# A change to a kernel

A Trainium2 kernel in raw Bass. Each change is traced through the code before it is run; then its result is given, and at the end why.

## The inputs

From the reference program:

~~~python
kernel_name = 'mk_decoder_postln_d2_seqx_r8_8e0897'
~~~

The reference program's inputs, by name, type and shape:

~~~text
x: float32 [4, 256, 256]
ctx_512: float32 [4, 512, 64]
L0_attn_Wq: float32 [256, 256]
L0_attn_Wk: float32 [256, 256]
L0_attn_Wv: float32 [256, 256]
L0_attn_Wo: float32 [256, 256]
L0_xattn_Wq: float32 [2048, 256]
L0_xattn_w_kc_q: float32 [16, 128, 192]
L0_xattn_w_kc_kv: float32 [16, 128, 64]
L0_xattn_W_qr: float32 [16, 192, 64]
L0_xattn_W_kr: float32 [16, 64, 64]
L0_xattn_Wo: float32 [256, 2048]
L0_ffn_gate_w: float32 [8, 256]
L0_ffn_w13: float32 [8, 512, 256]
L0_ffn_w2: float32 [8, 256, 256]
L0_ffn_sw1: float32 [256, 256]
L0_ffn_sw2: float32 [256, 256]
L0_ffn_sw3: float32 [256, 256]
L0_ffn_expert_bias: float32 [8]
L1_attn_w_qkv: float32 [768, 256]
L1_attn_q_norm_w: float32 [256]
L1_attn_k_norm_w: float32 [256]
L1_attn_w_o: float32 [256, 256]
L1_xattn_Wq: float32 [2048, 256]
L1_xattn_w_kc_q: float32 [16, 128, 192]
L1_xattn_w_kc_kv: float32 [16, 128, 64]
L1_xattn_W_qr: float32 [16, 192, 64]
L1_xattn_W_kr: float32 [16, 64, 64]
L1_xattn_Wo: float32 [256, 2048]
L1_ffn_gate_w: float32 [32, 256]
L1_ffn_Wg: float32 [32, 256, 96]
L1_ffn_Wu: float32 [32, 256, 96]
L1_ffn_Wd: float32 [32, 96, 256]
L1_ffn_cWg: float32 [16, 256, 128]
L1_ffn_cWu: float32 [16, 256, 128]
L1_ffn_cWd: float32 [16, 128, 256]
~~~

## The kernel

This version passes the check below. Parts that the changes do not touch are left out, as marked.

~~~python
from contextlib import ExitStack
import numpy as np
import concourse.bass as bass
from concourse import mybir
F32 = mybir.dt.float32
F32R = mybir.dt.float32r
BF16 = mybir.dt.bfloat16
I32 = mybir.dt.int32
U32 = mybir.dt.uint32
ALU = mybir.AluOpType
ACT = mybir.ActivationFunctionType
AX = mybir.AxisListType
# ... lines 13 to 26 left out
CAP = B * S
DUMMY = E1 * CAP // P
# ... lines 29 to 35 left out
def program(nc, a, out):
    ctx = ExitStack()
    with ctx:
        rounded_buffers = {}
        def rat(kb, n):
            if (kb, n) not in rounded_buffers:
                with nc.sbuf_tensor(f"below_rounded{len(rounded_buffers)}", [P, int(kb * 256)], F32), \
                        nc.sbuf_tensor(f"rounded_at_{int(kb * 1024)}_{n}", [P, n], F32R) as t:
                    rounded_buffers[kb, n] = t[:, :]
            return rounded_buffers[kb, n]
        with nc.sbuf_tensor("mem", [P, 53120], F32) as mem:
            pass
        ps = [ctx.enter_context(nc.psum_tensor(f"ps{i}", [P, 512], F32)) for i in range(8)]
        def sem(name):
            return ctx.enter_context(nc.semaphore(name))
        def at(kb, n, dt=F32, pattern=None, **k):
            words = n if dt != BF16 else n // 2
            v = mem[:, int(kb * 256):int(kb * 256) + words]
            v = v if dt == F32 else v.bitcast(dt)
            return v.rearrange(pattern, **k) if pattern else v
# ... lines 56 to 62 left out
        KH, KL = ([rat(kb + 2 * b, L) for b in range(B)] for kb in (32, 192))
        QS = [rat(40 + 2 * h, B * S // 2) for h in range(H)]
        PW = at(72, NPAIR * D, pattern="p (g n) -> p g n", g=NPAIR)
        PR = [at(kb, L) for kb in (80, 82, 84, 86, 200, 202)]
        SB = [[1, 2, 7], [0, 1, 2, 7]]
        CT = [at(kb, NPAIR * B * S, pattern="p (g s) -> p g s", g=NPAIR) for kb in (136, 136)]
# ... lines 69 to 136 left out
        vT = at(56, DC * B * S, pattern="p (c s) -> p c s", c=DC)
        oT0 = at(64, DC * B * S, pattern="p (c s) -> p c s", c=DC)
        A0 = [at(80 + 2 * i, DC * D, pattern="p (m f) -> p m f", m=DC) for i in range(2)]
        AT0 = [at(84 + 2 * i, DC * D, pattern="p (c e) -> p c e", c=DC) for i in range(2)]
        a0nm, a0sum, a0rec = (col(2 * B).rearrange("p (b m) -> p b m", m=2) for _ in range(3))
        SC0 = float(1.0 / np.sqrt(8))
        wq_0 = at(128, H * D, pattern="p (h d) -> p h d", h=H)
        kcqa_0 = at(144, H * K, pattern="p (h k) -> p h k", h=H)
        kcqb_0 = at(152, H * K, pattern="p (h k) -> p h k", h=H)
        wqr_0 = at(160, NPAIR * DQ, pattern="p (g q) -> p g q", g=NPAIR)
        wkr_0 = at(166, NPAIR * DK, pattern="p (g d) -> p g d", g=NPAIR)
        kckv_0 = at(168, H * DK, pattern="p (h d) -> p h d", h=H)
        wo_0 = at(40, H * D, pattern="p (h n) -> p h n", h=H)
        NW = at(180, DC * H * DK, pattern="p (c n) -> p c n", c=DC)
        T1a = at(88, H * DK, pattern="p (h d) -> p h d", h=H)
        T1b = at(92, H * DK, pattern="p (h d) -> p h d", h=H)
        T2 = at(96, H * DK, pattern="p (h d) -> p h d", h=H)
        T2T = at(80, NPAIR * K, pattern="p (g k) -> p g k", g=NPAIR)
        NWT = at(56, NPAIR * D, pattern="p (g n) -> p g n", g=NPAIR)
        kvraw = at(192, B * KC * DK, pattern="p (n d) -> p n d", d=DK)
# ... lines 157 to 167 stand in the diff
        mrow = at(40, 2 * E0 * B * S, BF16, "p (m s) -> p m s", m=2 * E0)
        q8 = at(72, 2 * NT * D, BF16, "p (s t d) -> p s t d", s=4, t=4)
        qT8 = at(94, 2 * DC * B * S, BF16, "p (s c t) -> p s c t", s=4, c=DC)
        shT = at(86, 2 * B * S, pattern="p (m s) -> p m s", m=2)
        QM = [at(160 + 16 * i, E0 * DC * 512, BF16, "p (e c s) -> p e c s", e=E0, c=DC) for i in range(2)]
        HM = [at(kb, E0 * DC * 512, BF16, "p (e c s) -> p e c s", e=E0, c=DC) for kb in (136, 160, 176, 104)]
        sw2T = at(192, 2 * D, pattern="p (c n) -> p c n", c=2)
        sw1T = at(200, DC * HID, pattern="p (c n) -> p c n", c=DC)
        sw3T = at(202, DC * HID, pattern="p (c n) -> p c n", c=DC)
        sg0 = [at(194, 512), at(196, 512)]
        sh0 = [at(194 + i, D) for i in range(4)]
        gate0, gate1 = col(DC * E0).rearrange("p (c e) -> p c e", c=DC), col(DC * E1).rearrange("p (c e) -> p c e", c=DC)
        iota, bias0 = col(E1), col(E0)
        blkP = [col(16) for _ in range(2)]
        limita = [col(3 * 16).rearrange("p (v b) -> p v b", v=3) for _ in range(2)]
        limitw = [ps[0][:, 48 * i:48 * i + 48].rearrange("p (v b) -> p v b", v=3) for i in range(2)]
        limit_of = col(3)
        score0, choice0 = (col(NT * E0).rearrange("p (t e) -> p t e", e=E0) for _ in range(2))
        max0 = col(NT * 8).rearrange("p (t e) -> p t e", e=8)
        idx0 = col(NT * 8).bitcast(U32).rearrange("p (t e) -> p t e", e=8)
# ... lines 188 to 194 left out
        wo1 = [at(kb, 2 * D, pattern="p (c n) -> p c n", c=2) for kb in (134, 202)]
# ... lines 196 to 198 left out
        SQ, SK = ([rat(kb + 8 * i, 4 * D) for i in range(2)] for kb in (144, 148))
        qS, kS = ([rat(kb + 8 * b, 8 * S).rearrange("p (c s) -> p c s", c=8) for b in range(B)] for kb in (40, 72))
        V1 = [rat(104 + 2 * t, 2 * D).rearrange("p (h v d) -> p h v d", h=NH1, v=2) for t in range(NT)]
        junk, rb = at(138, 512), at(136, 512)
        qh, ra, qk1 = ([at(kb + 2 * i, 512) for i in range(2)] for kb in (120, 124, 140))
        pr1 = [at(120 + 2 * i, 512) for i in range(5)]
        PTh, PTl = ([rat(kb, 512) for kb in kbs] for kbs in ((130, 132, 136), (138, 140, 142)))
# ... lines 206 to 220 left out
        slots = nc.dram_tensor("slots", ((DUMMY + 1) * P, ROW), F32).ap()
# ... lines 222 to 230 left out
        sg1, ab1 = (at(kb, 2 * 256, pattern="p (i n) -> p i n", i=2) for kb in (35, 37))
# ... lines 232 to 236 left out
        lg1, score1, rw1, rank1 = (at(kb, NT * E1, pattern="p (t e) -> p t e", e=E1) for kb in (47, 48, 49, 60))
        hot1, prod1 = (at(kb, NT * K1 * E1, pattern="p (t j e) -> p t j e", j=K1, e=E1) for kb in (50, 54))
# ... lines 239 to 247 left out
        R = [at(kb, NT * D, pattern="p (t d) -> p t d", t=NT) for kb in (48, 56)]
# ... lines 249 to 267 left out
        def _(sp):
# ... lines 269 to 275 left out
            load(sp, "kv", kvraw, a["kv"])
            load(sp, "kv", kvtab, a["kvtab"])
            load(sp, "a0o", wo0, a["a0_wo"])
            for dst, name in ((wqr_0, "x0_wqr"), (wkr_0, "x0_wkr"), (kcqa_0, "x0_kcqa"),
                              (kcqb_0[0:64], "x0_kcqb"), (wq_0, "x0_wq")):
                load(sp, "x0fold", dst, a[name])
            load(sp, "x0proj", kckv_0, a["x0_kckv"])
            load(sp, "route", gate0, a["f0_gate"])
            load(sp, "route", gate1, a["f1_gate"])
            load(sp, "route", iota, a["iota"])
            load(sp, "route", bias0, a["f0_bias"])
            load(sp, "route", cst, a["f1_cst"])
            for k in range(NW8):
                if k >= 3:
                    sp.wait_ge(q_c, k - 2)
                if k == 4:
                    sp.wait_ge(a0_s, B)
                    load(sp, "x0proj", wo_0, a["x0_wo"])
                if k == EARLY8:
                    sp.wait_ge(ld["route"], 80)
                    sp.dma_start(blocks_of(sums[0])[:, NT:NT + 1, :], empty_row[:, 0:D].unsqueeze(1)).then_inc(s_fill, 16)
# ... lines 297 to 303 stand in the diff
            load(sp, "sw", sw3T, a["f0_sw3"])
            load(sp, "sw", sw2T, a["f0_sw2"])
            load(sp, "a1n", nw1, a["a1_norm"])
            sp.wait_ge(f_wt_ev, NW8 // 2)
            sp.wait_ge(f_wt, NW8 // 2)
            sp.wait_ge(f_up, 4)
            load(sp, "a1tab", rope1, a["a1_rope"])
            load(sp, "a1tab", mask1, a["a1_mask"])
            load(sp, "a1w", wqkv, a["a1_wqkv"])
            for i in range(2):
                load(sp, "a1w", wo1[i], a["a1_wo"][:, 2 * i:2 * i + 2, :])
            sp.wait_ge(o_ready, 3 * NT)
            for dst, name in ((kckv_1, "x1_kckv"), (wo_1, "x1_wo")):
                load(sp, "x1proj", dst, a[name])
            sp.wait_ge(a1_qp, NT)
            for dst, name in ((wqr_1, "x1_wqr"), (wkr_1, "x1_wkr")):
                load(sp, "x1fold", dst, a[name])
            sp.wait_ge(o_ready, 4 * NT)
            for dst, name in ((wq_1, "x1_wq"), (kcq_1, "x1_kcq")):
                load(sp, "x1q", dst, a[name])
            load(sp, "x1tab", qtab, a["x1_tab"])
# ... lines 325 to 338 left out
            for i in range(TILES):
# ... lines 340 to 343 left out
                row = sp.value_load(where[0:1, 2, i:i + 1], min_val=0, max_val=DUMMY * P)
# ... lines 345 to 355 left out
        def _(pe):
# ... lines 357 to 359 left out
            def output_and_layernorm(n, product, router=None):
# ... lines 361 to 365 left out
                        pe.wait_ge(xT_ready, g - 1)
                    for c in range(DC):
                        mm = pe.transpose(ps[4 + t % 2][:, c * P:(c + 1) * P], X[:, t, c * P:(c + 1) * P], ident)
                    mm.then_inc(xTp_ready, 1)
                def logits(t):
                    dst, gate, done, per = router
                    pe.wait_ge(xT_ready, NT * n + t + 1)
                    if t == 0:
                        pe.wait_ge(ld["route"], 80)
                    for c in range(DC):
                        mm = pe.matmul(dst(t), XT[:, c, t * P:(t + 1) * P], gate[:, c, :],
                                       start=c == 0, stop=c == DC - 1)
                    if (t + 1) % per == 0:
                        mm.then_inc(done, 1)
                for t in range(NT):
                    g = NT * n + t
                    if g >= 2:
                        pe.wait_ge(y_added, g - 1)
                    product(t, ps[2 + t % 2][:, 0:D]).then_inc(o_ready, 1)
                    if t >= 2 and not last:
                        transposes(t - 2)
# ... lines 387 to 394 stand in the diff
                    for t in range(NT - 2, NT + 1):
                        if t < NT:
                            transposes(t)
                        if router:
                            logits(t - 1)
            def channel_attention():
                pe.wait_ge(ld["xT"], 16)
                pe.wait_ge(ld["a0qk"], 16)
                for t in range(NT):
                    if t >= 2:
                        pe.wait_ge(a0_qk_ev, t - 1)
                    for c in range(DC):
                        mm = pe.matmul(ps[t % 2][:, :], XT[:, c, t * P:(t + 1) * P], wqk[:, c, :],
                                       start=c == 0, stop=c == DC - 1)
                    mm.then_inc(a0_qk, 1)
                pe.wait_ge(ld["a0v"], 16)
                for k in range(4):
                    m, h = k // 2, k % 2
                    if k >= 2:
                        pe.wait_ge(a0_v_ev, k - 1)
# ... lines 415 to 532 left out
                    k = half * NPAIR + p
                    if p >= 3:
                        pe.wait_ge(x_qlo, k - 2)
                    elif half == 1:
                        pe.wait_ge(x_exp, UNITS // 2)
                    for c in range(DC):
                        mm = pe.matmul(ps[SB[0][k % 3]][:, :], NW[:, c, p * P:(p + 1) * P],
                                       XT[:, c, half * 512:(half + 1) * 512], start=c == 0, stop=c == DC - 1)
                    mm.then_inc(x_q, 1)
            def turned_probs_wait(lay, j, eng=pe):
                if lay == 0:
                    eng.wait_ge(x_tev_a, j + 1)
                elif j % 2:
                    eng.wait_ge(x_tev_d, j // 2 + 1)
                else:
                    eng.wait_ge(x_tev_a, UNITS + j // 2 + 1)
            def cross_attention(lay, first, end):
                u0, g0 = UNITS * lay, UNITS // 4 * lay
                for i in range(first, end + 8):
                    if i < end:
                        if i % (UNITS // 2) == 0:
# ... lines 554 to 560 stand in the diff
                        b, p = g // NPAIR, g % NPAIR
                        sb = SB[lay]
                        if i >= len(sb):
                            pe.wait_ge(x_exp, u0 + i + 1 - len(sb))
                        q = QS[2 * p + hh][:, (b % 2) * S + qt * P:(b % 2) * S + (qt + 1) * P]
                        pe.matmul(ps[sb[i % len(sb)]][:, :], q, KH[b], start=True, stop=False)
                        pe.matmul(ps[sb[i % len(sb)]][:, :], q, KL[b], start=False, stop=True).then_inc(x_s, 1)
                    j = i - 4
                    if first <= j < end:
                        pe.wait_ge(x_nrm, u0 + j + 1)
                        if j >= 2:
                            turned_probs_wait(lay, j - 2)
                        for k in range(KC):
                            mm = pe.transpose(ps[3 + j % 2][:, k * P:(k + 1) * P], PR[j % 6][:, k * P:(k + 1) * P], ident)
                        mm.then_inc(x_t, 1)
                    g = i // 4 - 2
                    if first <= 4 * g and i % 4 == 1:
                        b = g // NPAIR
                        turned_probs_wait(lay, 4 * g + 2)
                        turned_probs_wait(lay, 4 * g + 3)
                        if g >= 2:
                            pe.wait_ge(x_ctx, g0 + g - 1)
                        for k in range(KC):
                            for hh in range(2):
                                mm = pe.matmul(ps[5 + g % 2][64 * hh:64 * hh + 64, 0:S], KV[:, b * KC + k, 0, :],
                                               PT[g % 2][:, k, hh, :], start=k == 0, stop=k == KC - 1)
                        mm.then_inc(x_pv, 1)
            def cross_attention_out(lay):
                def product(t, bank):
                    pe.wait_ge(x_ctx, UNITS // 4 * lay + (NPAIR if t < 2 else UNITS // 4))
                    for p in range(NPAIR):
                        mm = pe.matmul(bank, CT[lay][:, p, t * P:(t + 1) * P], PW[:, p, :], start=p == 0, stop=p == NPAIR - 1)
                    return mm
                return product
            def weights_turned(f, bank, parts, copied):
                pe.wait_ge(q_d, 2 * f + 2)
                pe.wait_ge(f_wt_ev, copied)
                dst = bank[:, :].bitcast(BF16).rearrange("p (c n) -> p c n", c=DC)
                for kk in range(2):
                    for r in range(2):
                        for c in range(DC):
                            o = kk * 256 + r * P
# ... lines 603 to 609 stand in the diff
                for f in range(EARLY8 // 2, NW8 // 2):
                    weights_turned(f, ps[4 + f % 2], late8[2 * f - EARLY8:2 * f - EARLY8 + 2], f - 1)
                pe.wait_ge(f_hot, 1)
                for f in range(4 * E0):
                    j, e, h = f // (2 * E0), f // 2 % E0, f % 2
                    if f < 2:
                        pe.wait_ge(f_wt_ev, NW8 // 2)
                    if f >= 2:
                        pe.wait_ge(f_mr_ev, f - 1)
                    for t in range(4):
                        hot = hot0b[:, j, 4 * h + t, e:e + 1].to_broadcast([P, P])
                        mm = pe.matmul(ps[4 + f % 2][:, t * P:(t + 1) * P], hot, identb, start=True, stop=True)
                    mm.then_inc(f_mr, 1)
                def token_transposes(s):
                    pe.wait_ge(q_d, NW8 + 2 * s + 2)
                    if s >= 2:
                        pe.wait_ge(f_qt_ev, s - 1)
                    dst = ps[6 + s % 2][:, :].bitcast(BF16).rearrange("p (c t) -> p c t", c=DC)
                    for t in range(4):
                        for c in range(DC):
                            mm = pe.transpose(dst[:, c, t * P:(t + 1) * P], q8[:, s, t, c * P:(c + 1) * P], identb)
# ... lines 631 to 644 left out
                def hidden_transposes(s):
                    pe.wait_ge(q_d, NW8 + 8 + 2 * s + 2)
# ... lines 647 to 894 left out
                    pe.transpose(ps[4 + i % 2][:, P:2 * P], ab1[:, i % 2, I1:I1 + IC1], ident).then_inc(e_t, 1)
                def down(i):
                    pe.wait_ge(e_t_ev, i + 1)
                    if i >= 2:
                        pe.wait_ge(e_y, i - 1)
                    dst = ps[6 + i % 2][:, 0:D]
                    pe.matmul(dst, aT2[0:I1, i % 2, 0, :], mem[0:I1, bass.ds(at_large[i] + 4 * I1, D)], start=True, stop=False)
                    pe.matmul(dst, aT2[:, i % 2, 1, :], mem[:, bass.ds(at_small[i] + 4 * IC1, D)], start=False, stop=True)                      .then_inc(e_dn, 1)
                rows_turned(0)
                for n in range(TILES + 2):
                    if n + 1 < TILES:
                        rows_turned(n + 1)
                    if n < TILES:
                        gates(n)
                    if 1 <= n <= TILES:
                        acts_turned(n - 1)
                    if n >= 2:
                        down(n - 2)
            channel_attention()
            context_transposed(0)
# ... lines 915 to 921 stand in the diff
            experts_layer0()
            output_and_layernorm(2, experts_layer0_out)
            window_attention()
            output_and_layernorm(3, window_attention_out)
            fold_layer1()
            pe.wait_ge(fold_ev, FOLDS1)
            context_transposed(1)
            for half in range(2):
                queries_layer1(half)
                cross_attention(1, half * UNITS // 2, (half + 1) * UNITS // 2)
            output_and_layernorm(4, cross_attention_out(1), (lambda t: ps[RB[t // 2]][:, t % 2 * E1:(t % 2 + 1) * E1], gate1, e_log, 2))
            dispatch_layer1()
            experts_layer1()
        @block.vector
        def _(dve):
            def step(ins):
                link(dve, dve_step, "dve", ins)
            def output_and_layernorm(n):
                def normalise(t):
                    g = NT * n + t
                    dve.wait_ge(rstd_ready, g + 1)
                    dve.tensor_scalar(X[:, t, :], X[:, t, :], aggr[:, t, 0:1], rstd[:, t:t + 1],
                                      ALU.subtract, ALU.mult).then_inc(xn_ready, 1)
                for t in range(NT):
                    g = NT * n + t
                    if g == 0:
                        dve.wait_ge(ld["x"], 16)
                    dve.wait_ge(o_ready, g + 1)
                    dve.tensor_tensor(X[:, t, :], ps[2 + t % 2][:, 0:D], X[:, t, :], ALU.add).then_inc(y_added, 1)
                    dve.wait_ge(y_added, g + 1)
                    step(dve.bn_stats(stats, X[:, t, :]))
                    dve.bn_aggr(aggr[:, t, :], stats).then_inc(var_ready, 1)
                    dve.wait_ge(var_ready, g + 1)
# ... lines 955 to 963 stand in the diff
                    dve.wait_ge(a0_v, k + 1)
                    dve.tensor_copy(vT[:, k // 2, (k % 2) * 512:(k % 2 + 1) * 512], ps[2 + k % 2][:, :]).then_inc(a0_v_ev, 1)
                def neg_max(b):
                    dve.wait_ge(a0_s, b + 1)
                    sc = ps[4 + b % 2][:, :].rearrange("p (m f) -> p m f", m=DC)
                    step(dve.tensor_reduce(a0nm[:, b, :], sc, AX.X, ALU.max, negate=True))
                    dve.tensor_scalar(a0nm[:, b, :], a0nm[:, b, :], SC0, None, ALU.mult).then_inc(a0_max, 1)
# ... lines 971 to 977 stand in the diff
                    for m in range(DC):
                        last = dve.tensor_scalar(A0[b % 2][:, m, :], A0[b % 2][:, m, :], a0rec[:, b, m:m + 1], None, ALU.mult)
# ... lines 980 to 989 stand in the diff
                    if lay == 0:
                        dve.tensor_copy(KH[b], ps[6 + b % 2][:, :]).then_inc(kvt_hi, 1)
                        dve.wait_ge(kvt_hi, b + 1)
                    dve.tensor_tensor(KL[b], ps[6 + b % 2][:, :], KH[b].bitcast(F32), ALU.subtract).then_inc(kvt_ev, 1)
            def low_queries(k, bank):
                dve.wait_ge(x_qhi, k + 1)
                for hh in range(2):
                    r, o = slice(64 * hh, 64 * hh + 64), slice(64 - 64 * hh, 128 - 64 * hh)
                    q = QS[2 * (k % NPAIR) + hh]
                    last = dve.tensor_tensor(q[o, :], ps[bank][r, :], q[r, :].bitcast(F32), ALU.subtract)
                last.then_inc(x_qlo, 1)
            def cross_attention(lay, first, end):
                u0, g0 = UNITS * lay, UNITS // 4 * lay
                for i in range(first, end + 4):
                    if lay == 0 and i % (UNITS // 2) == 0 and i < end:
                        for k in range(8 * (2 * i // UNITS), 8 * (2 * i // UNITS) + 8):
                            low_queries(k, SB[0][k % 3])
                    if i < end:
                        dve.wait_ge(x_s, u0 + i + 1)
                        dve.tensor_reduce(nmax[:, i % 8:i % 8 + 1], ps[SB[lay][i % len(SB[lay])]][:, :], AX.X, ALU.max, negate=True)\
# ... lines 1010 to 1022 left out
                    if lay == 0:
                        k, part = EARLY8 + i // 5, i % 5
                        if k < NW8 and part < 3:
                            exponents(k, raww[k % 3], part)
                        if EARLY8 < k <= NW8 and part >= 3:
                            clipped(k - 1, rndw[(k - 1) % 4], late8[k - 1 - EARLY8], part - 3)
            def by_block(v):
                return v.rearrange("p (k b) -> p k b", b=BLK)
            def exponents(k, src, part=None):
                pw = blkP[k % 2]
                ex, limits = (expw[k % 2], limitw[k % 2]) if k < NW8 else (expa[k % 2], limita[k % 2])
                if part in (None, 0):
                    if k < NW8:
                        dve.wait_ge(raw_ld[k % 3], 16 * (k // 3 + 1))
                    if k >= 2:
                        dve.wait_ge(q_c, k - 1)
                    step(dve.tensor_scalar(ex.bitcast(I32), src.bitcast(I32), 0x7F800000, None, ALU.bitwise_and))
                if part in (None, 1):
                    step(dve.tensor_reduce(pw, by_block(ex), AX.X, ALU.max))
                    step(dve.tensor_tensor(limits, pw.unsqueeze(1).to_broadcast([P, 3, 16]),
                                           limit_of.unsqueeze(2).to_broadcast([P, 3, 16]), ALU.mult))
                if part in (None, 2):
                    dve.scalar_tensor_tensor(by_block(ex), by_block(ex), 1.5 * 2.0 ** 20, per_block(limits[:, 2, :]),
                                             ALU.mult, ALU.max).then_inc(q_a, 1)
            def per_block(v):
                return v.unsqueeze(2).to_broadcast([P, 16, BLK])
            def clipped(k, r, dst, part=None):
                limits = limitw[k % 2] if k < NW8 else limita[k % 2]
                if part in (None, 0):
                    dve.wait_ge(q_c, k + 1)
                    step(dve.tensor_tensor(by_block(r), by_block(r), per_block(limits[:, 0, :]), ALU.min))
                if part in (None, 1):
                    dve.tensor_tensor(by_block(dst), by_block(r), per_block(limits[:, 1, :]), ALU.max).then_inc(q_d, 1)
            def experts_layer0():
# ... lines 1057 to 1109 left out
                for n in range(9):
                    k = NW8 + n
                    if n < 8:
# ... lines 1113 to 1120 left out
                        exponents(k, rawa[k % 2])
                    if n >= 1:
                        clipped(k - 1, rnda[(k - 1) % 2], piece(n - 1))
# ... lines 1124 to 1133 left out
                for w in range(16):
                    k = NW8 + 8 + w // 2
# ... lines 1136 to 1140 left out
                    if w % 2 == 1:
                        dve.wait_ge(f_hh, w + 1)
                        exponents(k, rawa[k % 2])
                    if w % 2 == 1 and w >= 3:
                        clipped(k - 1, rnda[(k - 1) % 2], piece(w // 2 - 1))
                    if w == 15:
                        clipped(k, rnda[k % 2], piece(7))
# ... lines 1148 to 1301 left out
            def tables_layer1():
# ... lines 1303 to 1321 left out
                dve.tensor_scalar(where[:, 2, :], ps[3][:, 192:256], float(P), float(DUMMY * P), ALU.mult, ALU.add).then_inc(e_tabs, 1)
# ... lines 1323 to 1353 left out
                        acts(n)
                    if 1 <= n <= TILES:
                        acts_turned(n - 1)
                    if n >= 3:
                        weighted(n - 3)
                def normalise(t):
                    dve.wait_ge(rstd_ready, 5 * NT + t + 1)
                    dve.tensor_scalar(X[:, t, :], X[:, t, :], aggr[:, t, 0:1], rstd[:, t:t + 1],
                                      ALU.subtract, ALU.mult).then_inc(xn_ready, 1)
                for t in range(NT):
                    g = 5 * NT + t
                    dve.wait_ge(s_back[t // 4], 64)
                    dve.tensor_tensor(X[:, t, :], R[0][:, t, :], R[1][:, t, :], ALU.add).then_inc(y_added, 1)
                    dve.wait_ge(y_added, g + 1)
                    step(dve.bn_stats(stats, X[:, t, :]))
                    dve.bn_aggr(aggr[:, t, :], stats).then_inc(var_ready, 1)
                    dve.wait_ge(var_ready, g + 1)
                    if t >= 1:
                        normalise(t - 1)
                normalise(NT - 1)
            for v, limit in enumerate((448.0 * 2.0 ** -8, -448.0 * 2.0 ** -8, 1.5 * 2.0 ** 6)):
# ... lines 1375 to 1383 stand in the diff
            output_and_layernorm(1)
            experts_layer0()
            output_and_layernorm(2)
            window_attention()
            output_and_layernorm(3)
            fold_layer1()
            context_transposed(1)
            for half in range(2):
                rotated_queries(half)
                cross_attention(1, half * UNITS // 2, (half + 1) * UNITS // 2)
            output_and_layernorm(4)
            for b in range(B):
                route_layer1(b)
            tables_layer1()
            experts_layer1()
        @block.scalar
        def _(act):
            def fold_copied(k):
                act.wait_ge(fold_mm, k + 1)
                folded(k, lambda dst, src: act.activation(dst, src, ACT.Copy)).then_inc(fold_ev_0, 1)
            def output_and_layernorm(n):
                if n == SUBLAYERS - 1:
                    return
                for t in range(-2 if n == 0 else 0, NT):
# ... lines 1408 to 1415 stand in the diff
                    act.wait_ge(xTp_ready, g + 1)
                    act.activation(XT[:, :, t * P:(t + 1) * P],
                                   ps[4 + t % 2][:, 0:D].rearrange("p (c s) -> p c s", c=DC), ACT.Copy)\
                       .then_inc(xT_ready, 1)
            def channel_attention():
                for t in range(NT):
                    act.wait_ge(a0_qk, t + 1)
                    act.activation(qk[:, t, :], ps[t % 2][:, :], ACT.Copy).then_inc(a0_qk_ev, 1)
                def exps(b):
                    act.wait_ge(a0_max, b + 1)
                    if b >= 2:
                        act.wait_ge(a0_t, b - 1)
                    for m in range(DC):
                        last = act.activation(A0[b % 2][:, m, :], ps[4 + b % 2][:, m * D:(m + 1) * D], ACT.Exp,
                                              bias=a0nm[:, b, m:m + 1], scale=SC0, accum_out=a0sum[:, b, m:m + 1])
                    last.then_inc(a0_exp, 1)
                exps(0)
                exps(1)
                for b in range(B):
                    if b + 2 < B:
                        exps(b + 2)
                    act.wait_ge(a0_av, b + 1)
                    act.activation(oT0[:, :, b * S:(b + 1) * S],
                                   ps[2 + b % 2][:, :].rearrange("p (m s) -> p m s", m=DC), ACT.Copy).then_inc(a0_o_ev, 1)
            def high_queries(k, bank):
                for hh in range(2):
                    r = slice(64 * hh, 64 * hh + 64)
                    last = act.activation(QS[2 * (k % NPAIR) + hh][r, :], ps[bank][r, :], ACT.Copy)
                last.then_inc(x_qhi, 1)
            def cross_attention(lay, first, end):
                u0, g0 = UNITS * lay, UNITS // 4 * lay
                for i in range(first, end + 9):
                    if lay == 0 and i % (UNITS // 2) == 0 and i < end:
                        if i:
                            act.wait_ge(x_s, i)
                        for k in range(8 * (2 * i // UNITS), 8 * (2 * i // UNITS) + 8):
# ... lines 1452 to 1458 stand in the diff
                            act.wait_ge(x_t, u0 + i - 5)
                        act.activation(PR[i % 6], ps[SB[lay][i % len(SB[lay])]][:, :], ACT.Exp, bias=nmax[:, i % 8:i % 8 + 1],
                                       accum_out=esum[:, i % 8:i % 8 + 1]).then_inc(x_exp, 1)
                    j = i - 4
                    if first <= j < end and (lay == 0 or j % 2 == 0):
                        g = j // 4
                        act.wait_ge(x_t, u0 + j + 1)
                        if g >= 2:
                            act.wait_ge(x_pv, g0 + g - 1)
                        act.activation(PT[g % 2][:, :, j % 2, (j // 2 % 2) * P:(j // 2 % 2 + 1) * P],
                                       ps[3 + j % 2][:, :].rearrange("p (k s) -> p k s", k=KC), ACT.Copy)\
                           .then_inc(x_tev_a, 1)
                    g = i // 4 - 3
                    if i % 4 == 0 and first <= 4 * g:
                        b, p = g // NPAIR, g % NPAIR
                        act.wait_ge(x_pv, g0 + g + 1)
                        act.activation(CT[lay][:, p, b * S:(b + 1) * S], ps[5 + g % 2][:, 0:S], ACT.Copy).then_inc(x_ctx, 1)
            def weights_copied(f, bank):
                act.wait_ge(f_wt, f + 1)
                dst = w13T[:, :, f * 512:(f + 1) * 512] if f < 8 else w2T[:, :, (f - 8) * 512:(f - 7) * 512]
                act.activation(dst, bank[:, :].bitcast(BF16).rearrange("p (c n) -> p c n", c=DC), ACT.Copy).then_inc(f_wt_ev, 1)
            def experts_layer0():
                act.wait_ge(f_log, 1)
                act.activation(score0.rearrange("p t e -> p (t e)"), ps[0][:, 0:NT * E0], ACT.Sigmoid).then_inc(f_sig, 1)
                for f in range(EARLY8 // 2, NW8 // 2):
                    weights_copied(f, ps[4 + f % 2])
# ... lines 1485 to 1571 left out
            def experts_layer1():
                for b in range(B):
                    two = slice(2 * b, 2 * b + 2)
                    act.wait_ge(e_log, b + 1)
                    act.wait_ge(e_cent, b + 1)
                    act.activation(score1[:, two, :].rearrange("p t e -> p (t e)"), ps[RB[b]][:, 0:64], ACT.Sigmoid).then_inc(e_sig, 1)
                    act.activation(rw1[:, two, :].rearrange("p t e -> p (t e)"), lg1[:, two, :].rearrange("p t e -> p (t e)"), ACT.Exp)\
                       .then_inc(e_exp, 1)
                def rows_turned(i):
                    act.wait_ge(e_xt, i + 1)
                    if i >= 2:
                        act.wait_ge(e_gu, i - 1)
                    act.activation(xT1[:, i % 2, :, :], ps[i % 2][:, 0:D].rearrange("p (c s) -> p c s", c=DC), ACT.Copy).then_inc(e_xte, 1)
                rows_turned(0)
                for n in range(TILES):
                    if n + 1 < TILES:
                        rows_turned(n + 1)
                    act.wait_ge(e_gu, n + 1)
                    if n >= 2:
                        act.wait_ge(e_a, n - 1)
                    act.activation(sg1[:, n % 2, 0:I1 + IC1], ps[2 + n % 2][:, 0:I1 + IC1], ACT.Silu).then_inc(e_silu, 1)
# ... lines 1593 to 1600 stand in the diff
            experts_layer0()
            output_and_layernorm(2)
            window_attention()
            output_and_layernorm(3)
            for half in range(2):
                narrow_queries(half)
                cross_attention(1, half * UNITS // 2, (half + 1) * UNITS // 2)
            output_and_layernorm(4)
            experts_layer1()
        @block.gpsimd
        def _(pool):
            def step(ins):
                link(pool, pool_step, "pool", ins)
            def output_and_layernorm(n):
# ... lines 1615 to 1621 stand in the diff
                step(pool.tensor_scalar(vareps[:, t:t + 1], aggr[:, t, 1:2], 1.0, LN_EPS, ALU.mult, ALU.add))
                pool.tensor_tensor(rstd[:, t:t + 1], vareps[:, t:t + 1], mhalf, ALU.pow).then_inc(rstd_ready, 1)
            def rotate_context():
                pool.wait_ge(ld["kv"], 32)
                def by_batch(v, d0, d1):
                    return v.rearrange("p (b k) d -> p b k d", b=B)[:, :, :, d0:d1]
                def table(i, d0, d1):
                    return kvtab[:, i:i + 1, :, d0:d1].to_broadcast([P, B, KC, d1 - d0])
                hf = DK // 2
                pool.tensor_tensor(by_batch(KV[:, :, 0, :], 0, DK), by_batch(kvraw, 0, DK), table(0, 0, DK), ALU.mult)
                pool.tensor_tensor(by_batch(kvtmp, 0, hf), by_batch(kvraw, hf, DK), table(1, 0, hf), ALU.mult)
                step(pool.tensor_tensor(by_batch(kvtmp, hf, DK), by_batch(kvraw, 0, hf), table(1, hf, DK), ALU.mult))
                pool.tensor_tensor(KV[:, :, 1, :], KV[:, :, 0, :], kvtmp, ALU.add).then_inc(kv_rot, 1)
                pool.wait_ge(kv_rot, 1)
                pool.tensor_copy(KV[:, :, 0, :], KV[:, :, 1, :]).then_inc(kv_rot, 1)
            def cross_attention(lay):
                u0 = UNITS * lay
                for i in range(UNITS):
                    pool.wait_ge(x_rec, u0 + i + 1)
                    pool.tensor_scalar(PR[i % 6], PR[i % 6], rinv[:, i % 8:i % 8 + 1], 1.0, ALU.mult, ALU.mult)\
                        .then_inc(x_nrm, 1)
                    k, part = EARLY8 + i // 5, i % 5
                    if lay == 0 and k < NW8 and part >= 3:
                        rounded(k, raww[k % 3], expw[k % 2], rndw[k % 4], part - 3)
            def rounded(k, src, ex, r, part=None):
# ... lines 1647 to 1649 left out
                if part in (None, 1):
                    if 4 <= k < EARLY8 + 4:
                        pool.wait_ge(f_wt, min((k - 4) // 2 + 1, EARLY8 // 2))
# ... lines 1653 to 1656 left out
            def experts_layer0():
                for n in range(16):
                    k = NW8 + n
# ... lines 1660 to 1687 left out
                        .then_inc(a1_nm, 1)
            def experts_layer1():
                pool.wait_ge(s_fill, 16 * (NW8 - EARLY8 + 2))
                for t in range(NT):
                    pool.wait_ge(e_pos, t // 2 + 1)
                    for j in range(K1):
                        pool.indirect_dma_start(slots, bass.IndirectOffsetOnAxis(ap=pos[:, t, j:j + 1].bitcast(U32), axis=0),
                                                XW[:, t, :], None, bounds_check=DUMMY * P - 1, oob_is_err=True).then_inc(s_scat, 16)
                pool.wait_ge(s_keep, 16 * NT)
                for i in range(TILES):
                    pool.wait_ge(e_y, i + 1)
                    if i >= 2:
                        pool.wait_ge(s_add[i % 2], 16 * (i // 2))
                    pool.indirect_dma_start(sums[i % 2], bass.IndirectOffsetOnAxis(ap=rows1[:, i % 8, IDX:IDX + 1].bitcast(U32), axis=0),
                                            y1[:, i % 4, :], None, bounds_check=B * S + P - 1, oob_is_err=True,
                                            compute_op=ALU.add).then_inc(s_add[i % 2], 16)
            pool.memset(ones, 1.0)
            pool.memset(onesb, 1.0)
            pool.memset(mhalf2, -0.5)
            step(pool.memset(mhalf, -0.5))
# ... lines 1708 to 1714 stand in the diff
            output_and_layernorm(1)
            experts_layer0()
            output_and_layernorm(2)
            window_attention()
            output_and_layernorm(3)
            cross_attention(1)
            output_and_layernorm(4)
            experts_layer1()
            output_and_layernorm(5)
def layouts(i):
    f = np.float32
    def rows(w, n=P):
        w = np.asarray(w)
        return np.ascontiguousarray(w.reshape(w.shape[0] // n, n, w.shape[1]).transpose(1, 0, 2))
    def T(w):
        return np.asarray(w).T
    def rope(length, dim, pairs):
        inv = (f(1.0) / f(10000.0) ** (np.arange(0, dim, 2, dtype=f) / f(dim))).astype(f)
        fr = np.arange(length, dtype=f)[:, None] * inv[None, :]
        s, c = np.sin(fr), np.cos(fr)
# ... lines 1735 to 1815 left out
    cst[:E1, 435] = e * (CAP // P) - DUMMY
# ... lines 1817 to 1832 left out
~~~

## The check

Each version is built for the chip and then run in the instruction-level simulator with its race detector on. The run must end, and the outputs must be finite and agree with the reference within bounds. A version can fail by a data race, a semaphore race, a deadlock, NaN or inf, wrong values, a read of memory that it has not written, or a refusal by the build. The simulator fills memory that was never written with NaN and refuses most reads of bytes that still belong to an earlier tile. The race detector takes semaphore waits and drains, with what follows from them, as order. Queue order serves between TensorE's matmuls and transposes, except in the row-tile case below; on another engine it does not order a compute instruction's write after an earlier compute instruction's read, whatever the distance. It also counts as data races, when nothing orders them, two engines on one PSUM bank and 32-partition quadrant, reads included; two matmuls from different row tiles of one tiling mode into one bank and quadrant; and two Pool instructions in which different Q7 cores both read or both write the same 16 partitions, the cores being counted from each operand's start partition. A wait on an engine's compute instruction covers its earlier compute instructions. Most reads of SBUF or PSUM bytes last written under another tensor's name are refused, padding included.

## Change 1, to the kernel above

~~~diff
--- before.py
+++ after.py
@@ -157,11 +157,11 @@
         kvtmp = at(196, B * KC * DK, pattern="p (n d) -> p n d", d=DK)
         kvtab = at(188, 2 * KC * DK, pattern="p (a k d) -> p a k d", a=2, k=KC)
         FOLDS0, FOLDS1 = 20, 28
-        NW8, EARLY8 = 24, 12
+        NW8, EARLY8 = 24, 8
         raww = [at(176, 512), at(178, 512), col(512)]
         expw = [at(172, 512), at(174, 512)]
         rndw = [at(188 + i, 512, BF16) for i in range(4)]
-        late8 = [at(kb, 512, BF16) for kb in [128 + i for i in range(8)] + [168 + i for i in range(4)]]
+        late8 = [at(kb, 512, BF16) for kb in [120 + i for i in range(16)]]
         rawa, expa, rnda = [at(152, 512), at(154, 512)], [at(156, 512), at(158, 512)], [at(82, 512, BF16), at(83, 512, BF16)]
         w13T = at(104, DC * E0 * 2 * HID, BF16, "p (c n) -> p c n", c=DC)
         w2T = at(120, 2 * E0 * D, BF16, "p (c n) -> p c n", c=2)
@@ -297,7 +297,7 @@
                     sp.dma_start(blocks_of(sums[1]), empty_row[:, 0:D].unsqueeze(1).to_broadcast([P, NT + 1, D])).then_inc(s_fill, 16)
                 sp.dma_start(raww[k % 3], a["f0_w"][:, k, :]).then_inc(raw_ld[k % 3], 16)
                 if k >= EARLY8:
-                    b0, b1 = 22 * (k - EARLY8), min(22 * (k - EARLY8) + 22, DUMMY + 1)
+                    b0, b1 = 17 * (k - EARLY8), min(17 * (k - EARLY8) + 17, DUMMY + 1)
                     sp.dma_start(blocks_of(slots)[:, b0:b1, :], empty_row.unsqueeze(1).to_broadcast([P, b1 - b0, ROW])).then_inc(s_fill, 16)
             sp.wait_ge(o_ready, 2 * NT)
             load(sp, "sw", sw1T, a["f0_sw1"])
@@ -387,8 +387,8 @@
                     if n == 0:
                         fold_layer0(4 + 2 * t)
                         fold_layer0(5 + 2 * t)
-                    if n == 0 and t in (0, 2, 6):
-                        early_weights(2 + (t + 1) // 3)
+                    if n == 0 and t in (2, 6):
+                        early_weights(t // 3 + 1)
                     if t >= 3 and router:
                         logits(t - 3)
                 if not last:
@@ -554,7 +554,7 @@
                             if lay == 0:
                                 queries_layer0(2 * i // UNITS)
                                 if i == 0:
-                                    early_weights(5)
+                                    early_weights(3)
                             pe.wait_ge(x_qlo, 16 * lay + 8 * (2 * i // UNITS) + 8)
                             pe.wait_ge(kvt_ev, B * lay + B)
                         g, qt, hh = i // 4, i // 2 % 2, i % 2
@@ -603,7 +603,7 @@
                             mm = pe.transpose(dst[:, c, o:o + P], parts[kk][:, r * 256 + c * P:r * 256 + (c + 1) * P], identb)
                 mm.then_inc(f_wt, 1)
             def early_weights(f):
-                weights_turned(f, ps[1 if f < 5 else 3], [rndw[(2 * f + kk) % 4] for kk in range(2)], f)
+                weights_turned(f, ps[1 if f < 3 else 3], [rndw[(2 * f + kk) % 4] for kk in range(2)], f)
             def experts_layer0():
                 pe.wait_ge(xT_ready, 2 * NT)
                 pe.wait_ge(q_d, NW8)
@@ -915,7 +915,7 @@
             pe.wait_ge(s_identb, 1)
             for k in (0, 2):
                 fold_start(k)
-                early_weights(k // 2)
+            early_weights(0)
             output_and_layernorm(0, channel_attention_out)
             cross_attention(0, 0, UNITS)
             output_and_layernorm(1, cross_attention_out(0), (lambda t: ps[0][:, t * E0:(t + 1) * E0], gate0, f_log, NT))
@@ -955,9 +955,9 @@
                     if t >= 1:
                         normalise(t - 1)
                     if n == 0 and t % 2 == 0:
-                        exponents(8 + t // 2, raww[(8 + t // 2) % 3])
+                        exponents(4 + t // 2, raww[(4 + t // 2) % 3])
                     elif n == 0:
-                        clipped(7 + t // 2, rndw[(7 + t // 2) % 4], rndw[(7 + t // 2) % 4])
+                        clipped(3 + t // 2, rndw[(3 + t // 2) % 4], rndw[(3 + t // 2) % 4])
                 normalise(NT - 1)
             def channel_attention():
                 for k in range(4):
@@ -971,7 +971,6 @@
                 neg_max(0)
                 neg_max(1)
                 dve.wait_ge(a0_qk_ev, NT)
-                exponents(0, raww[0])
                 for b in range(B):
                     dve.wait_ge(a0_exp, b + 1)
                     step(dve.reciprocal(a0rec[:, b, :], a0sum[:, b, :]))
@@ -980,10 +979,8 @@
                     last.then_inc(a0_nrm, 1)
                     if b + 2 < B:
                         neg_max(b + 2)
-                    exponents(b + 1, raww[(b + 1) % 3])
                     dve.wait_ge(a0_t, b + 1)
                     dve.tensor_copy(AT0[b % 2].rearrange("p c e -> p (c e)"), ps[6 + b % 2][:, :]).then_inc(a0_t_ev, 1)
-                    clipped(b, rndw[b % 4], rndw[b % 4])
             def context_transposed(lay):
                 for b in range(B):
                     dve.wait_ge(kvt_mm, B * lay + b + 1)
@@ -1375,9 +1372,10 @@
                 step(dve.memset(limit_of[:, v:v + 1], limit))
             channel_attention()
             context_transposed(0)
-            for k in range(5, 8):
+            for k in range(4):
                 exponents(k, raww[k % 3])
-                clipped(k - 1, rndw[(k - 1) % 4], rndw[(k - 1) % 4])
+                if k >= 1:
+                    clipped(k - 1, rndw[(k - 1) % 4], rndw[(k - 1) % 4])
             output_and_layernorm(0)
             clipped(EARLY8 - 1, rndw[(EARLY8 - 1) % 4], rndw[(EARLY8 - 1) % 4])
             cross_attention(0, 0, UNITS)
@@ -1408,8 +1406,8 @@
                     if n == 0 and t + 2 < NT:
                         fold_copied(4 + 2 * (t + 2))
                         fold_copied(5 + 2 * (t + 2))
-                    if n == 0 and t + 2 in (0, 2, 6):
-                        weights_copied(2 + (t + 3) // 3, ps[1])
+                    if n == 0 and t + 2 in (2, 6):
+                        weights_copied((t + 2) // 3 + 1, ps[1])
                     if t < 0:
                         continue
                     g = NT * n + t
@@ -1452,7 +1450,7 @@
                             act.wait_ge(x_q, k + 1)
                             high_queries(k, SB[0][k % 3])
                         if i == 0:
-                            weights_copied(5, ps[3])
+                            weights_copied(3, ps[3])
                     if i < end:
                         act.wait_ge(x_max, u0 + i + 1)
                         if i >= 6:
@@ -1593,8 +1591,7 @@
             channel_attention()
             for k in range(4):
                 fold_copied(k)
-                if k % 2:
-                    weights_copied(k // 2, ps[1])
+            weights_copied(0, ps[1])
             output_and_layernorm(0)
             cross_attention(0, 0, UNITS)
             output_and_layernorm(1)
@@ -1615,7 +1612,7 @@
                 for t in range(NT):
                     rstd_of(NT * n + t, t)
                     if n == 0 and t % 2 == 0:
-                        k = 8 + t // 2
+                        k = 4 + t // 2
                         rounded(k, raww[k % 3], expw[k % 2], rndw[k % 4])
             def rstd_of(g, t):
                 pool.wait_ge(var_ready, g + 1)
@@ -1708,7 +1705,7 @@
             pool.wait_ge(ld["ident"], 16)
             pool.tensor_copy(identb, ident).then_inc(s_identb, 1)
             rotate_context()
-            for k in range(8):
+            for k in range(4):
                 rounded(k, raww[k % 3], expw[k % 2], rndw[k % 4])
             output_and_layernorm(0)
             cross_attention(0)
~~~

### Trace

1. The hunks in diff order.
 - Constants: EARLY8 12→8 with NW8=24; `late8` becomes 16 slots of 1 KiB at 120..136 KB, where it was 8 at 128..136 and 4 at 168..172.
 - SP: slot fill chunks go from 22 to 17 blocks, counted on s_fill.
 - PE `output_and_layernorm`: `early_weights` is called at t in (2, 6) with `t // 3 + 1`, where it was (0, 2, 6) with `2 + (t + 1) // 3`.
 - PE `cross_attention`: `early_weights(5)`→`(3)`.
 - PE `early_weights`: bank ps[1] if f < 3, else ps[3].
 - PE main: `early_weights(0)` once, after both `fold_start` calls.
 - DVE `output_and_layernorm`: k starts at 4 (exponents) and 3 (clipped).
 - DVE `channel_attention`: the interleaved exponents and clipped calls are removed.
 - DVE main: a loop over k=0..3.
 - ACT: `weights_copied` at t+2 in (2, 6) with `(t + 2) // 3 + 1`; then `weights_copied(3, ps[3])`; then one `weights_copied(0, ps[1])` after four `fold_copied`.
 - Pool: k = 4 + t//2, and a first loop of 4.

2. Fill count. Columns `0:64` of a pair of tiles give E1=32, and CAP=1024, so DUMMY=256 and 257 blocks are needed. With 16 trips of 17, the last has b0=17*15=255 and b1=min(272,257)=257, which is non-empty and complete. Pool waits `16 * (NW8 - EARLY8 + 2)` = 16*18, matching 16 slot fills plus the two sums fills. This closes.

3. Do the late slots cover one another's readers? `w2T` lies at 120..128. Copy f=8 writes 120..121 and 124..125, which are late8[0] and late8[4]. `weights_turned(f)` reads late8[2f-8] and [2f-7], so slots 0..7 are read at f=4..7. The copy waits `f_wt, f + 1` = 9, after those transposes. The same holds for f=9, 10 and 11. Whether another tensor lives at 120..128 during layer 0 cross attention is declared in left-out lines 69 to 136, so nothing is claimed there.

4. Quantizer pipeline on DVE and Pool. The DVE loop runs exponents 0,1,2,3 with clipped 0,1,2. `output_and_layernorm(0)` adds exponents 4,5,6,7 at even t and clipped 3,4,5,6 at odd t. Then `clipped(EARLY8 - 1)` is clipped(7). Pool does rounded 0..3, then 4..7. All 8 early pieces are handled once each, and cross attention starts at k=8. The counts of exponents, rounded and clipped agree.

5. Could the removed exponents in `channel_attention` starve SP? SP at k=3 waits `q_c, 1` and at k=4 waits `q_c, 2` before loading `wo_0`. Those increments come from Pool `rounded(0)` and `(1)`, which need DVE exponents 0 and 1. DVE issues them after `context_transposed(0)`, whose kvt_mm PE produces before `fold_start`. exponents(3) needs the second load of raww[0], which needs only q_c≥1. No cycle is visible at this stage.

6. First early piece. PE runs `early_weights(0)`: it waits q_d≥2 (clipped 0 and 1 give that) and f_wt_ev≥0, then increments f_wt to 1. ACT `weights_copied(0)` waits f_wt≥1 and increments f_wt_ev to 1. This closes.

7. Do the new index formulas give the sequence 0,1,2,3? PE in `output_and_layernorm(0)`:
 - t=2: 2//3+1 = 0+1 = 1.
 - t=6: 6//3+1 = 2+1 = 3.
 The old formula gave t=0→2, t=2→3, t=6→2+7//3=4, with 5 in cross attention: consecutive. The new sequence is 0, 1, 3 and then 3 again in cross attention. Piece 2 is never issued.

8. ACT in the same pass. At t+2=2: 2//3+1=1. At t+2=6: 6//3+1=3. ACT skips piece 2 as well, so the two sides match each other but not the counters.

9. Counters at piece 1. PE waits q_d≥4 and f_wt_ev≥1, then f_wt=2. clipped(3) at DVE t=1 makes q_d=4; it waits on q_c 4 from Pool `rounded(3)`, which has no f_wt wait because k<4. PE at t=2 follows `product(2)`, which needs y_added 1. ACT waits f_wt≥2 and raises f_wt_ev to 2. This piece passes.

10. Counters at PE t=6. The call is `early_weights(3)`, hence `weights_turned(3, ps[3], ..., 3)`. It runs `pe.wait_ge(q_d, 2 * f + 2)` = 8, then `pe.wait_ge(f_wt_ev, copied)` = 3. At this point f_wt_ev has had exactly two increments, from pieces 0 and 1. The only printed increment is the one in `weights_copied`.

11. Who could supply the third? ACT's next call is `weights_copied(3, ps[1])`, which starts with `act.wait_ge(f_wt, f + 1)` = 4. f_wt has two increments, and the next would come from the PE call that is itself waiting for f_wt_ev≥3. PE waits on ACT and ACT waits on PE.

12. The first wait, q_d≥8, is also unsatisfiable at t=6. q_d=8 needs clipped(7), which DVE reaches only after its whole `output_and_layernorm(0)`, including t=7. DVE at t=7 waits `o_ready, g + 1` = 8, which PE's `product(7)` would supply after t=6. PE is therefore stuck on q_d at t=6 even before the f_wt_ev wait. This is a second independent cycle.

13. Does an earlier fault precede it? rndw reuse is guarded by `pool.wait_ge(f_wt, min((k - 4) // 2 + 1, ...))`: k=4,5 wait for 1 and k=6,7 for 2, all reached. Pieces 0 and 1 go to ps[1] with f_wt_ev≥1 between them. The bank expression for f=3 would pick ps[3], shared with the product banks, while ACT names ps[1], but neither is reached. Bodies of the fold functions are left out; nothing printed shows a race with ps[1].

14. Weighing: the cycle at t=6 of the first layernorm is fixed by integer arithmetic and holds on every schedule. The other risk, the tenant of 120..128 KB, arises later in cross attention and is unseen. The forecast is that PE stops in `early_weights(3)`, with ACT, DVE and SP stalling behind it.

Verdict before the run: it deadlocks (chance of passing: 3 in 100).

### Result

The version deadlocked.

~~~text
DeadlockException: Deadlock detected!
simulate(): machine quiescent with 27 timeline(s) still parked — deadlock:
  core 0 I-12257: parked on SemWait { wait: SyncWait { sync_type: semaphore, id: 110, ant_name: Some("out_ready"), wait_mode: sem_ge_imm, wait_value: Some(8), wait_reg: None }, receive_overhead_ns: 7 }
  core 0 I-1556: parked on SemWait { wait: SyncWait { sync_type: semaphore, id: 159, ant_name: Some("q_clipped"), wait_mode: sem_ge_imm, wait_value: Some(8), wait_reg: None }, receive_overhead_ns: 12 }
  core 0 I-16709: parked on SemWait { wait: SyncWait { sync_type: semaphore, id: 172, ant_name: Some("f_wT_psum"), wait_mode: sem_ge_imm, wait_value: Some(4), wait_reg: None }, receive_overhead_ns: 8 }
[cut]
~~~

## Trying a fix

Steps 7 to 12 found it: `t // 3 + 1` gives 1, 3 at t=2, 6, so PE parks on q_clipped 8, ACT on f_wT_psum 4, and DVE presumably on out_ready 8; the message is cut. Both engines need piece 2 at that place.

~~~diff
--- before.py
+++ after.py
@@ -389,5 +389,5 @@
                         fold_layer0(5 + 2 * t)
                     if n == 0 and t in (2, 6):
-                        early_weights(t // 3 + 1)
+                        early_weights(t // 4 + 1)
                     if t >= 3 and router:
                         logits(t - 3)
@@ -1408,5 +1408,5 @@
                         fold_copied(5 + 2 * (t + 2))
                     if n == 0 and t + 2 in (2, 6):
-                        weights_copied((t + 2) // 3 + 1, ps[1])
+                        weights_copied((t + 2) // 4 + 1, ps[1])
                     if t < 0:
                         continue
~~~

The index becomes 1 at t=2 and 2 at t=6 on both engines. Piece 2 needs q_d 6, given by clipped(5) at t=5, and f_wt_ev 2, given by piece 1; piece 3 stays in cross attention on ps[3]. The sequence is then 0 to 3, each once. The remaining risk is `late8` at 120..128 KB, whose tenant during cross attention may stand in a left-out line. Chance of passing: 66 in 100.

The patched version passed the check.

By the printed code, pieces 0 to 3 now each go through PE and ACT once, and the run shows that the `late8` placement and the 17-block fills pass the check; the patched version was not run on a chip. The patch cures the fault: it corrects the index on both engines, adds no wait and gives up no part of the change. The two lines were run only together.

## Why change 1 failed

On in-order streams, a wait can end only if its producer can reach the increment without needing a later step of the waiting engine. The rule comes from the code's waits. Before the change, `2 + (t + 1) // 3` at t in (0, 2, 6) gave consecutive pieces, each of which DVE could clip without a later step of PE. A chip would likely hang too (not run): the Trainium skill's page on debugging hangs lists an unsatisfiable set of semaphore waits as a cause.

The trace in hindsight. The forecast was right. Step 7 decided it with the sequence of pieces, and step 12 found the cycle that holds PE. Step 11 is false where it has "the PE call that is itself waiting for f_wt_ev≥3". PE is parked earlier, on q_d≥8, and never reaches that wait; step 12 sets this right. The f_wt_ev≥3 wait is still unsatisfiable in the failing code, since only two increments precede it, and the patched version has neither fault. Step 3 left the tenants of 120..128 KB open because of left-out lines, and step 13 left the fold bodies open. The patched version keeps the new `late8` placement and the 17-block fills, so the check accepts both.

To carry over. When pipeline pieces are renumbered, list the piece numbers for every call site in order. Then compare each call's semaphore threshold with the increments that its producer can issue without a later step of the waiting engine.
